# A change to a kernel

A Trainium2 kernel in Tile. Each change is traced through the code before it is run; then its result is given, and at the end why.

## The inputs

From the reference program:

~~~python
kernel_name = 'mk_gnn_resnorm_d4_gnn_r8_89de73'
~~~

The reference program's inputs, by name, type and shape:

~~~text
x: float32 [12500, 64]
src: int32 [200000]
dst: int32 [200000]
edge_type_33: int32 [200000]
edge_weight1: float32 [200000, 1]
L0_gnn_relation_emb: float32 [32, 64]
L1_gnn_msg_W: float32 [2, 64, 129]
L1_gnn_msg_b: float32 [2, 64]
L1_gnn_gru_Wih: float32 [2, 192, 64]
L1_gnn_gru_bih: float32 [2, 192]
L1_gnn_gru_Whh: float32 [2, 192, 64]
L1_gnn_gru_bhh: float32 [2, 192]
L2_gnn_W1_l: float32 [64, 16]
L2_gnn_b1: float32 [16]
L2_gnn_W1_r: float32 [64, 16]
L2_gnn_W2_l: float32 [16, 64]
L2_gnn_b2: float32 [64]
L2_gnn_W2_r: float32 [16, 64]
L3_gnn_W1_l: float32 [128, 64]
L3_gnn_b1: float32 [128]
L3_gnn_W1_r: float32 [128, 64]
L3_gnn_W2_l: float32 [64, 128]
L3_gnn_b2: float32 [64]
L3_gnn_W2_r: float32 [64, 128]
~~~

## The kernel

This version passes the check below. Parts that the changes do not touch are left out, as marked.

~~~python
from contextlib import ExitStack
import numpy as np
import concourse.bass as bass
import concourse.tile as tile
from concourse import mybir
from concourse.bass import ds
from concourse.masks import make_identity
from concourse._compat import with_exitstack
F32 = mybir.dt.float32
BF16 = mybir.dt.bfloat16
I32 = mybir.dt.int32
I16 = mybir.dt.int16
AF = mybir.ActivationFunctionType
OP = mybir.AluOpType
# ... lines 15 to 17 left out
PSUM = bass.MemoryType.PSUM
DRAM = bass.MemoryType.DRAM
P = 128
# ... lines 21 to 24 left out
NP = NB * P
LAST = N - (NB - 1) * P
EP, EJ = 125, 1600
NREL = 33
G = 7
SB = 4 * G
# ... lines 31 to 37 left out
GB = 4
XW = D + 3
HW = D + 4
MIN_NORM = 1e-15
assert EP * EJ == E and VJ * VP == NT and VP <= P and NCH * CH == NB and EJ % SCAT == 0
F16 = mybir.dt.float16
GN = 2 * P
NG = NB // 2
WC = 36
WIN = WC * P
GA = 52
RC = 9
SMP = 8
NPAY = 6
# ... lines 52 to 58 stand in the diff
RW = D + 5
HN = D + 8
assert NB == 2 * NG and NG % HG == 0 and NG % IG == 0 and WC % RC == 0 and GA >= NG and EJ % SMP == 0
@with_exitstack
def general(ctx: ExitStack, tc: tile.TileContext, ins, out: bass.AP):
    nc = tc.nc
    vec, act, pool, pe = nc.vector, nc.scalar, nc.gpsimd, nc.tensor
    tt, ts, stt, copy = vec.tensor_tensor, vec.tensor_scalar, vec.scalar_tensor_tensor, vec.tensor_copy
    const = ctx.enter_context(tc.tile_pool(name="const", bufs=1))
    dram = ctx.enter_context(tc.tile_pool(name="dram", bufs=1, space=DRAM))
# ... lines 69 to 74 left out
    def weights(name, shape):
        t = const.tile(shape, F32, name=f"w_{name}")
        nc.sync.dma_start(out=t, in_=ins[name])
        return t
    rel = const.tile([NREL, D + 2], F32, name="rel")
    nc.sync.dma_start(out=rel[:, 0:D], in_=ins["rel"])
    msg_e = const.tile([P, 2, D], F32, name="msg_e")
    nc.sync.dma_start(out=msg_e, in_=ins["msg_e"].rearrange("t k f -> k t f"))
    msg_n = const.tile([XW, 2, D], F32, name="msg_n")
    nc.sync.dma_start(out=msg_n, in_=ins["msg_n"].rearrange("t k f -> k t f"))
    gru_i = const.tile([D + 1, 2, 3 * D], F32, name="gru_i")
    nc.sync.dma_start(out=gru_i, in_=ins["gru_i"].rearrange("t k f -> k t f"))
    gru_h = const.tile([XW, 2, 3 * D], F32, name="gru_h")
    nc.sync.dma_start(out=gru_h, in_=ins["gru_h"].rearrange("t k f -> k t f"))
    s1_w = weights("s1", [XW, 32])
    s2_w = weights("s2", [33, D])
# ... lines 91 to 94 left out
    nc.sync.dma_start(out=t2_b, in_=ins["t2_b"].to_broadcast([P, D]))
    meta_s = dram.tile([P * NT, 4], F32, name="meta_s")
    meta_d = dram.tile([P * NT, 2], F32, name="meta_d")
    blk_s = dram.tile([1, NT], I32, name="blk_s")
    blk_d = dram.tile([1, NT], I32, name="blk_d")
    with ExitStack() as st:
        sp = st.enter_context(tc.tile_pool(name="sort", bufs=1))
        sw = st.enter_context(tc.tile_pool(name="sort_w", bufs=2))
# ... lines 103 to 105 left out
        before = sp.tile([P, P], F32, name="before")
        pool.affine_select(out=before, in_=ones, compare_op=OP.is_gt, fill=0.0, base=0,
# ... lines 108 to 113 left out
        for k in ("src", "dst", "etype", "eweight"):
            keys[k] = sp.tile([EP, EJ], F32 if k == "eweight" else I32, name=f"k_{k}")
            nc.sync.dma_start(out=keys[k], in_=ins[k])
# ... lines 117 to 125 left out
        for key, other, meta, w, blk in (("src", "dst", meta_s, 4, blk_s), ("dst", "src", meta_d, 2, blk_d)):
            ki = keys[key]
# ... lines 128 to 140 left out
            for b in range(NB):
                junk = sw.tile([EP, EJ], BF16, name="junk")
                ts(junk, kb, float(b), None, OP.is_equal, OP.add, accum_out=cnt[:, b : b + 1])
# ... lines 144 to 156 left out
            tt(base, end, ntf, OP.subtract)
            stt(base, base, float(P), pre, OP.mult, OP.add)
            ts(base, base, 1.0, None, OP.subtract)
            ge = sp.tile([VP, VJ, NB], F32, name="ge")
            tt(ge, tile_no.unsqueeze(2).to_broadcast([VP, VJ, NB]),
               end[:VP].unsqueeze(1).to_broadcast([VP, VJ, NB]), OP.is_ge)
# ... lines 163 to 169 left out
            for b in range(NB):
                m = sw.tile([EP, EJ], I16, name="m")
                ts(m, kb, float(b), None, OP.is_equal)
                run = sw.tile([EP, EJ], F32, name="run")
                vec.tensor_tensor_scan(run, ones_e, m, base[:, b : b + 1], OP.mult, OP.add)
                vec.copy_predicated(slot, m, run)
# ... lines 176 to 181 left out
            stt(pos, lane, float(NT), si, OP.mult, OP.add)
            with tc.For_i(0, EJ, SCAT) as j:
# ... lines 184 to 188 left out
                for c in range(SCAT):
                    s = pool.indirect_dma_start(
                        out=meta[:, :], out_offset=bass.IndirectOffsetOnAxis(ap=pc[:, c : c + 1], axis=0),
# ... lines 192 to 243 left out
    def sum_rows(table, w, meta, mw, blk):
        vec.memset(acc[:, : NB * w], 0.0)
        with ExitStack() as st:
            wp = st.enter_context(tc.tile_pool(name="sum_w", bufs=4))
            pp = st.enter_context(tc.tile_pool(name="sum_p", bufs=4, space=PSUM))
            with tc.For_i(0, NT, TI) as i:
                used.clear()
                mt, bt, ix = load_tiles(wp, meta, mw, blk, i)
                for v0 in range(0, TI, G):
# ... lines 253 to 255 left out
                    oh = wp.tile([P, G, P], F32, name="oh")
# ... lines 257 to 271 left out
        act.activation(v, v, AF.Sqrt, bias=eps, scale=1.0 / D)
# ... lines 273 to 276 left out
    with tc.tile_pool(name="c0", bufs=2) as cp:
# ... lines 278 to 290 left out
    def hyper_nodes():
        table = dram.tile([NP, D + 2], F32, name="tab_h", bufs=2)
        with tc.tile_pool(name="hn", bufs=2) as cp:
# ... lines 294 to 310 left out
    def edge_coefficients(cp, T, HS, RS, dots):
        t_hd, t_tr = dots
        def new(name, pair=False):
            return cp.tile([P, 2, SB] if pair else [P, SB], F32, name=name)
        def both(a):
            return a.unsqueeze(1).to_broadcast([P, 2, SB])
        p2, a = new("p2"), new("a")
        copy(p2, HS[:, :, D + 2])
        copy(a, HS[:, :, D + 3])
        n2, s2 = new("n2", True), new("s2", True)
# ... lines 321 to 324 left out
        q1, f, fi = new("q1"), new("f"), new("fi")
# ... lines 326 to 328 left out
        hd = new("hd", True)
# ... lines 330 to 332 left out
        sc, ni = new("sc", True), new("ni", True)
# ... lines 334 to 336 left out
        y2, xy = new("y2", True), new("xy", True)
# ... lines 338 to 341 left out
        den = new("den", True)
# ... lines 343 to 346 left out
        A, B, D1 = new("A", True), new("B", True), new("D1", True)
# ... lines 348 to 366 left out
        X2 = new("X2", True)
        ts(X2, D1, -1.0, 1.0, OP.mult, OP.add)
        den = new("den1")
# ... lines 370 to 377 left out
        m2 = new("m2")
        tt(m2, c2, D1[:, 1, :], OP.mult)
        ts(m2, m2, -1.0, 1.0, OP.mult, OP.add)
        rt = new("rt", True)
# ... lines 382 to 385 left out
        sq = new("sq", True)
        act.activation(sq, rt, AF.Sqrt)
        vec.reciprocal(sq, sq)
        proj = new("proj")
# ... lines 390 to 394 left out
        uh, ut, ur = new("uh"), new("ut"), new("ur")
# ... lines 396 to 409 left out
        den = new("den1")
# ... lines 411 to 415 left out
        wh = new("wh")
# ... lines 417 to 439 left out
        large = cp.tile([P, SB], I16, name="large")
# ... lines 441 to 453 left out
        lg = new("lg")
# ... lines 455 to 464 left out
    def hyper_hop(table):
        w = D + 2
        vec.memset(acc, 0.0)
        with ExitStack() as st:
            wp = st.enter_context(tc.tile_pool(name="hop_w", bufs=2))
            cp = st.enter_context(tc.tile_pool(name="hop_c", bufs=1))
            pp = st.enter_context(tc.tile_pool(name="hop_p", bufs=1, space=PSUM))
            with tc.For_i(0, NT, TI) as i:
                used.clear()
                mt, bt, ix = load_tiles(wp, meta_s, 4, blk_s, i)
                for s0 in range(0, TI, SB):
                    T = wp.tile([P, SB, D + 2], F32, name="T")
                    HS = wp.tile([P, SB, HW], F32, name="HS")
                    RS = wp.tile([P, SB, D + 2], F32, name="RS")
                    oh = wp.tile([P, SB, P], F32, name="oh")
                    t_hd = wp.tile([P, 2, SB], F32, name="t_hd")
                    t_tr = wp.tile([P, SB], F32, name="t_tr")
                    for g0 in range(0, SB, G):
# ... lines 483 to 498 left out
                        ph = pp.tile([P, G, HW], F32, name="ph")
                        pr = pp.tile([P, G, D + 2], F32, name="pr")
# ... lines 501 to 512 left out
                    wh, wt, wr = edge_coefficients(cp, T, HS, RS, (t_hd, t_tr))
# ... lines 514 to 534 left out
    for hop in range(2):
        hyper_hop(hyper_nodes())
        av = acc_of(D + 2)
        with tc.tile_pool(name="c1", bufs=2) as cp:
# ... lines 539 to 563 left out
    for r in range(2):
# ... lines 565 to 569 left out
        with ExitStack() as st:
            wp = st.enter_context(tc.tile_pool(name="gru_w", bufs=2))
            pp = st.enter_context(tc.tile_pool(name="gru_p", bufs=1, space=PSUM))
            for b0, n in groups():
# ... lines 574 to 589 left out
                at = wp.tile([D + 1, GB, P], F32, name="at")
# ... lines 591 to 608 left out
    with tc.tile_pool(name="c2", bufs=2) as cp:
# ... lines 610 to 613 left out
    with ExitStack() as l2:
# ... lines 615 to 618 left out
        with ExitStack() as st:
            wp = st.enter_context(tc.tile_pool(name="s1_w", bufs=2))
            pp = st.enter_context(tc.tile_pool(name="s1_p", bufs=2, space=PSUM))
# ... lines 622 to 627 left out
                py = pp.tile([P, GB, 32], F32, name="py")
# ... lines 629 to 647 left out
        with ExitStack() as st:
            wp = st.enter_context(tc.tile_pool(name="s2_w", bufs=2))
            pp = st.enter_context(tc.tile_pool(name="s2_p", bufs=2, space=PSUM))
# ... lines 651 to 656 left out
                py = pp.tile([P, GB, D], F32, name="py")
# ... lines 658 to 667 left out
    with ExitStack() as st:
        wp = st.enter_context(tc.tile_pool(name="t_w", bufs=2))
        pp = st.enter_context(tc.tile_pool(name="t_p", bufs=2, space=PSUM))
        for b0, n in groups():
# ... lines 672 to 683 left out
            ph = pp.tile([P, GB, P], F32, name="ph")
# ... lines 685 to 696 left out
    with tc.tile_pool(name="c3", bufs=2) as cp:
# ... lines 698 to 717 left out
def fast(ctx: ExitStack, tc: tile.TileContext, ins, out: bass.AP, flag):
    nc = tc.nc
    vec, act, pool, pe = nc.vector, nc.scalar, nc.gpsimd, nc.tensor
    tt, ts, stt, copy = vec.tensor_tensor, vec.tensor_scalar, vec.scalar_tensor_tensor, vec.tensor_copy
    const = ctx.enter_context(tc.tile_pool(name="const", bufs=1))
    dram = ctx.enter_context(tc.tile_pool(name="dram", bufs=1, space=DRAM))
# ... lines 724 to 729 left out
    iota_p = iota("iota_p", [P, 2], [[P, 2]], mult=1)
# ... lines 731 to 734 left out
    slc = const.tile([P, NG, NG], F16, name="slc")
    d_cols = dram.tile([P, NG, NG], F16, name="d_cols")
    wgt = dram.tile([P, NG, NG], F32, name="wgt")
    hop_rows = dram.tile([NG, NS, 3, HG, P], F16, name="hop_rows")
# ... lines 739 to 742 left out
    with ExitStack() as st:
        sp = st.enter_context(tc.tile_pool(name="sort", bufs=1))
        begin = sp.tile([1, NG], I32, name="begin")
        with ExitStack() as pre:
            sw = pre.enter_context(tc.tile_pool(name="list", bufs=1))
# ... lines 748 to 762 left out
            at = sw.tile([1, NG], F32, name="at")
# ... lines 764 to 783 left out
        wp = st.enter_context(tc.tile_pool(name="bk_w", bufs=2))
        pp = st.enter_context(tc.tile_pool(name="bk_p", bufs=1, space=PSUM))
# ... lines 786 to 796 left out
        later = fixed("later", [WC, WC, P], BF16)
# ... lines 798 to 808 left out
        for b in range(NG):
            at = nc.sync.value_load(begin[0:1, b : b + 1], min_val=0, max_val=EP * EJ - WIN)
# ... lines 811 to 825 left out
            pr = pp.tile([P, WC // RC, 512], F32, name="pr")
# ... lines 827 to 874 left out
            if k == IG - 1:
                bs = slice(b + 1 - IG, b + 1)
                nc.sync.dma_start(out=wgt[:, :, bs], in_=ws)
                for i, r in enumerate((hr[:NG], hr[NG:], yr)):
                    nc.sync.dma_start(out=hop_rows[:, b // IG, i, :, :], in_=r)
# ... lines 880 to 885 left out
        ts(sums[:, 0:1], high, float(P), None, OP.is_gt)
# ... lines 887 to 889 left out
        both = fixed("both", [1, 2], F32)
        copy(both, pf)
        ts(both[:, 1:2], both[:, 1:2], float(EP * EJ), None, OP.not_equal)
        tt(both[:, 0:1], both[:, 0:1], both[:, 1:2], OP.add)
        copy(flag, both[:, 0:1])
    def rows(t):
        return t.rearrange("(b p) w -> p b w", p=P)
    x_in = ins["x"]
# ... lines 898 to 906 left out
    def split(cp, o, x, w):
# ... lines 908 to 910 left out
        tt(r, x, o[:, :, 0:w], OP.subtract)
        act.copy(o[:, :, w : 2 * w], r)
        tt(o[:, :, 2 * w : 3 * w], r, o[:, :, w : 2 * w], OP.subtract)
    def layer_norm(cp, o, y):
# ... lines 915 to 918 left out
        tt(y, y, s.unsqueeze(2).to_broadcast([P, n, D]), OP.subtract)
# ... lines 920 to 923 left out
        act.activation(v, v, AF.Sqrt, bias=eps, scale=1.0 / D)
        vec.reciprocal(v, v)
        tt(o, y, v.unsqueeze(2).to_broadcast([P, n, D]), OP.mult)
# ... lines 927 to 931 left out
    hk = hops.enter_context(tc.tile_pool(name="hop_k", bufs=1))
    HE = slice(3, 3 + D)
    iota_r = hk.tile([P, GN, HG], F16, name="iota_r")
    pool.iota(iota_r, pattern=[[1, GN], [0, HG]], base=0, channel_multiplier=0, allow_small_or_imprecise_dtypes=True)
    relx = hk.tile([P, TW], BF16, name="relx")
    iota_f = hk.tile([P, 1], F32, name="iota_f")
    nident = hk.tile([P, P], BF16, name="nident")
    ts(nident, ident, -1.0, None, OP.mult)
    tabx = hk.tile([P, NB, 3 * TW], BF16, name="tabx")
    with ExitStack() as st:
        cp = st.enter_context(tc.tile_pool(name="c0", bufs=2))
        rel = cp.tile([P, 1, TW], F32, name="rel", bufs=1)
        vec.memset(rel, 0.0)
        nc.sync.dma_start(out=rel[:NREL, 0, 3:], in_=ins["rel"])
# ... lines 946 to 949 left out
        ts(n_rel, rel[:, 0, 1:2], MIN_NORM**2, None, OP.max)
        act.activation(rel[:, 0, 0:1], n_rel, AF.Sqrt)
        vec.reciprocal(rel[:, 0, 2:3], rel[:, 0, 0:1])
        rx = cp.tile([P, 1, 3 * TW], BF16, name="rx", bufs=1)
        split(cp, rx, rel, TW)
        vec.memset(relx, 0.0)
        for i in range(3):
            nc.sync.dma_start(out=relx[i * NREL : (i + 1) * NREL, :], in_=rx[:NREL, 0, i * TW : (i + 1) * TW])
        copy(iota_f, iota_p[:, 0:1])
        for at, by in ((NREL, NREL), (2 * NREL, NREL), (3 * NREL, 1000)):
            n_rel = cp.tile([P, 1], F32, name="n_rel")
            ts(n_rel, iota_p[:, 0:1], float(at), -float(by), OP.is_ge, OP.mult)
            tt(iota_f, iota_f, n_rel, OP.add)
    def hyper_nodes(res):
        table = dram.tile([NP, TW], F32, name="tab_h", bufs=2)
        heads = dram.tile([NP, 3 * RW], BF16, name="heads", bufs=2)
        with tc.tile_pool(name="hn", bufs=2) as cp:
            H = cp.tile([P, NB, HN], F32, name="H", bufs=1)
            for c, cs in chunks():
                t = cp.tile([P, CH, D], F32, name="t")
                if res is None:
                    load_x(t, c)
                    copy(H[:, cs, HE], t)
                else:
                    nc.sync.dma_start(out=t, in_=rows(res)[:, cs, :])
# ... lines 975 to 979 left out
            ts(s, H[:, :, 1], MIN_NORM**2, None, OP.max)
            n = cp.tile([P, NB], F32, name="n", bufs=1)
            act.activation(n, s, AF.Sqrt)
            copy(H[:, :, 0], n)
            act.activation(s, n, AF.Tanh)
            vec.reciprocal(n, n)
            copy(H[:, :, 2], n)
            nc.sync.dma_start(out=rows(table), in_=H[:, :, 0:TW])
# ... lines 988 to 994 left out
            ts(s, s, MIN_NORM, None, OP.max)
            copy(H[:, :, D + 6], s)
            vec.reciprocal(s, s)
            copy(H[:, :, D + 7], s)
            for c, cs in chunks():
                hx = cp.tile([P, CH, 3 * RW], BF16, name="hx")
                split(cp, hx, H[:, cs, 3:], RW)
                split(cp, tabx[:, cs, :], H[:, cs, 0:TW], TW)
                nc.sync.dma_start(out=rows(heads)[:, cs, :], in_=hx)
        return table, heads
    def mean_direction(cp, o, t, cs):
        tt(o, t, dinv[:, cs].unsqueeze(2).to_broadcast([P, CH, D]), OP.mult)
        q = cp.tile([P, CH, D], F32, name="q")
        act.activation(q, o, AF.Square)
        s = cp.tile([P, CH], F32, name="md_s")
        vec.tensor_reduce(s, q, AX.X, OP.add)
        ts(s, s, 1e-24, None, OP.max)
# ... lines 1012 to 1152 stand in the diff
            wp = st.enter_context(tc.tile_pool(name="hop_w", bufs=2))
            cp = st.enter_context(tc.tile_pool(name="hop_c", bufs=1))
            pp = st.enter_context(tc.tile_pool(name="hop_p", bufs=2, space=PSUM))
            st.enter_context(tc.manual_schedule(engines={PE, DVE, mybir.EngineType.Activation, mybir.EngineType.Pool}))
            head, T, HS, RS, cols, coef, wx, mx, ps, gen, pm, oh = ({} for _ in range(12))
            def front(n):
                k, g = divmod(n, NS)
                if g == 0:
                    head[k] = wp.tile([P, 2, 3 * RW], BF16, name="hx")
                    nc.sync.dma_start(out=head[k], in_=rows(heads)[:, 2 * k : 2 * k + 2, :])
                    if extra:
                        wk = wp.tile([P, NG], F32, name="wk")
                        nc.sync.dma_start(out=wk, in_=wgt[:, k, :])
                        wx[k] = wp.tile([P, NG, 4], BF16, name="wx", bufs=4)
                        pool.tensor_copy(wx[k][:, :, 0], wk)
                        pool.tensor_tensor(wk, wk, wx[k][:, :, 0], OP.subtract)
# ... lines 1169 to 1201 stand in the diff
                act.copy(HS[n], ph)
                act.copy(T[n], pt)
                act.copy(RS[n], pr)
            def dots(n):
                k, g = divmod(n, NS)
                s = slice(g * HG, (g + 1) * HG)
                if g == 0:
                    cols[k] = (wp.tile([P, 2, HT, 3], F32, name="nn"), wp.tile([P, HT, 5], F32, name="hc"),
                               wp.tile([P, 2, HT], F32, name="hd"), wp.tile([P, HT], F32, name="t_tr"))
                nn, hc, hd, t_tr = cols[k]
# ... lines 1212 to 1215 left out
                q = wp.tile([P, 3, HG, D], F32, name="q", bufs=1)
# ... lines 1217 to 1219 left out
                for i, o in enumerate((hd[:, 0, s], hd[:, 1, s], t_tr[:, s])):
                    vec.tensor_reduce(o, q[:, i], AX.X, OP.add)
                    yield
            def weigh_tails(n):
                k, g = divmod(n, NS)
                c = coef[k][1][:, g * HG : (g + 1) * HG].unsqueeze(2).to_broadcast([P, HG, D])
                tt(T[n][:, :, 3:], T[n][:, :, 3:], c, OP.mult)
                yield
            def weigh(n, rels):
                k, g = divmod(n, NS)
                x = RS[n][:, :, 3:] if rels else HS[n][:, :, 0:D]
                for t in range(HG):
                    act.mul(x[:, t, :], x[:, t, :], coef[k][2 * rels][:, g * HG + t : g * HG + t + 1])
            def add(n):
                pm[n] = pp.tile([P, HG, D], F32, name="pm")
                for i, x in enumerate((HS[n][:, :, 0:D], RS[n][:, :, 3:], T[n][:, :, 3:])):
                    pe.matmul(pm[n], ident, x, start=i == 0, stop=i == 2, skip_group_check=True)
                del HS[n], T[n], RS[n]
            def part(n, i):
                if i == 0:
                    mx[n] = wp.tile([P, HG, w], BF16, name="mx")
                x = pm[n] if i == 2 else pm[n].bitcast(BF16).rearrange("p g (d h) -> p g d h", h=2)[:, :, :, 1]
                act.activation(mx[n][:, :, i * D : (i + 1) * D], x, AF.Relu)
            def less(n, i):
                pe.matmul(pm[n], nident, mx[n][:, :, i * D : (i + 1) * D], start=False, stop=True, skip_group_check=True)
            def onehots(n):
                k, g = divmod(n, NS)
# ... lines 1247 to 1255 stand in the diff
                    ps[k] = pp.tile([P, 2, w], F32, name="ps", bufs=1)
                for t in range(HG):
                    for q in range(2):
                        pe.matmul(ps[k][:, q, :], oh[n][:, q * P : (q + 1) * P, t], mx[n][:, t, :],
                                  start=g + t + q == 0, stop=g * HG + t == HT - 1, skip_group_check=True)
                del mx[n], pm[n], oh[n]
            def finish(k):
                parts = wp.tile([P, 2, w], F32, name="parts", bufs=1)
# ... lines 1264 to 1269 left out
                ks = slice(2 * k, 2 * k + 2)
                nc.sync.dma_start(out=rows(res)[:, ks, :], in_=t)
                if extra:
                    x = parts[:, :, 3 * D :]
                    pool.tensor_tensor(x[:, :, 1], x[:, :, 1], x[:, :, 2], OP.add)
                    pool.tensor_tensor(wc[:, ks, 0], x[:, :, 0], x[:, :, 1], OP.add)
                    pool.tensor_copy(wc[:, ks, 1], x[:, :, 3])
            def chain(*gens):
# ... lines 1278 to 1298 stand in the diff
            for s in range(n_all + lag_m + 3):
                def has(lag):
                    return 0 <= s - lag < n_all
                fr = front(s) if has(0) else None
                def more():
                    if fr is not None:
                        next(fr, None)
# ... lines 1306 to 1312 stand in the diff
                    bulk.append(onehots(s - lag_m))
                if has(lag_d):
                    bulk.append(dots(s - lag_d))
                if has(lag_m + 2) and (s - lag_m - 2) % NS == NS - 1:
                    bulk.append(finish((s - lag_m - 2) // NS))
                bulk = chain(*bulk)
                k, g = divmod(s - lag_d - NS, NS)
                if 0 <= k < NG and g < len(PLAN):
                    if g == 0:
                        gen[k] = edge_coefficients(cp, *cols[k])
                    for _ in phases(k, *PLAN[g]):
                        next(bulk, None)
                for _ in bulk:
# ... lines 1326 to 1330 left out
                    weigh(s - lag_w, 0)
                if has(lag_m):
                    part(s - lag_m, 1)
                more()
                if has(lag_m):
                    less(s - lag_m, 1)
                if has(lag_w):
# ... lines 1338 to 1343 stand in the diff
                if has(lag_w):
                    add(s - lag_w)
            assert not (gen or pm or mx or HS)
    res = None
# ... lines 1348 to 1354 stand in the diff
    hops.close()
    keep = ctx.enter_context(tc.tile_pool(name="keep", bufs=1))
    def weights(name, shape):
        t = keep.tile(shape, F32, name=f"w_{name}")
        nc.sync.dma_start(out=t, in_=ins[name])
        return t
    msg_e = keep.tile([P, 2, D], F32, name="msg_e")
    nc.sync.dma_start(out=msg_e, in_=ins["msg_e"].rearrange("t k f -> k t f"))
    msg_n = keep.tile([XW, 2, D], F32, name="msg_n")
    nc.sync.dma_start(out=msg_n, in_=ins["msg_n"].rearrange("t k f -> k t f"))
    gru_i = keep.tile([D + 1, 2, 3 * D], F32, name="gru_i")
    nc.sync.dma_start(out=gru_i, in_=ins["gru_i"].rearrange("t k f -> k t f"))
    gru_h = keep.tile([XW, 2, 3 * D], F32, name="gru_h")
    nc.sync.dma_start(out=gru_h, in_=ins["gru_h"].rearrange("t k f -> k t f"))
    s1_w = weights("s1", [XW, 32])
    s2_w = weights("s2", [33, D])
# ... lines 1371 to 1374 left out
    nc.sync.dma_start(out=t2_b, in_=ins["t2_b"].to_broadcast([P, D]))
    X = keep.tile([P, NB, XW], F32, name="X")
    H = keep.tile([P, NB, XW], F32, name="H")
    with tc.tile_pool(name="c1", bufs=2) as cp:
        for c, cs in chunks():
# ... lines 1380 to 1384 left out
            nc.sync.dma_start(out=r, in_=rows(res)[:, cs, :])
            e = cp.tile([P, CH, D], F32, name="e")
            mean_direction(cp, e, r, cs)
            stt(e, e1, 0.5, e, OP.mult, OP.add)
            stt(e, t, 0.25, e, OP.mult, OP.add)
# ... lines 1390 to 1394 left out
    tabs = ctx.enter_context(tc.tile_pool(name="tabs", bufs=1))
    PG = 2 * HG
    iota_r = tabs.tile([P, GN, PG], F16, name="iota_r")
    pool.iota(iota_r, pattern=[[1, GN], [0, PG]], base=0, channel_multiplier=0, allow_small_or_imprecise_dtypes=True)
    dlc = tabs.tile([P, NG, NG], F16, name="dlc")
    nc.sync.dma_start(out=dlc, in_=d_cols)
    acc = tabs.tile([P, NB, D + 1], F32, name="acc")
    xs = tabs.tile([P, NB, 3 * D], BF16, name="xs")
    def table_of(x, w):
        with tc.tile_pool(name="split", bufs=2) as cp:
            for c, cs in chunks():
                split(cp, xs[:, cs, :], x[:, cs, :], w)
    def sum_pass(name, g_rows, s_cols, w, extra=0):
        wx = 3 * w + extra
        nj = min(HG, 512 // wx)
        with ExitStack() as st:
            wp = st.enter_context(tc.tile_pool(name=f"{name}_w", bufs=2))
            pp = st.enter_context(tc.tile_pool(name=f"{name}_p", bufs=2, space=PSUM))
            with tc.For_i(0, NG, IG) as i:
                sc = wp.tile([P, IG, NG], F16, name="sc", bufs=1)
                copy(sc, s_cols[:, ds(i, IG), :])
                parts = wp.tile([P, IG, 2, wx], F32, name="parts", bufs=1)
                pend, jobs = [], []
                def scatter(last=False):
                    while len(pend) > (0 if last else 1):
                        js, gb = pend.pop(0)
# ... lines 1421 to 1426 left out
                def flush():
# ... lines 1428 to 1430 left out
                    pend.append((list(jobs), gb))
                    jobs.clear()
                    scatter()
                for k in range(IG):
                    ps = pp.tile([P, 2, wx], F32, name="ps")
                    for j0 in range(0, NG, PG):
                        n = min(PG, NG - j0)
                        row = wp.tile([P, PG, P], F16, name="row", bufs=4)
                        nc.sync.dma_start(out=row[:, :n, :], in_=g_rows[ds(i + k, 1), j0 : j0 + n, :].rearrange(
                            "o g p -> o (g p)").to_broadcast([P, n * P]))
                        o = wp.tile([P, 2, PG, P], BF16, name="o")
                        for q in range(2):
                            ts(o[:, q, :n, :], row[:, :n, :], iota_p[:, q : q + 1], None, OP.is_equal)
                        s = wp.tile([P, GN, PG], BF16, name="s")
                        tt(s[:, :, :n], iota_r[:, :, :n], sc[:, k, j0 : j0 + n].unsqueeze(1).to_broadcast([P, GN, n]),
                           OP.is_equal)
                        for j in range(j0, j0 + n):
                            if not jobs:
                                pg = pp.tile([P, nj, wx], F32, name="pg", bufs=4)
                            for q in range(2):
                                pe.matmul(pg[:, len(jobs), :], o[:, q, j - j0, :], xs[:, 2 * j + q, 0:wx],
                                          start=q == 0, stop=q == 1)
                            jobs.append((k, j, s, ps))
# ... lines 1454 to 1462 left out
                if extra:
# ... lines 1464 to 1466 left out
    for r in range(2):
        cur = X if r == 0 else H
        table_of(cur[:, :, 0:D], D)
        sum_pass(f"gs{r}", d_rows, slc, D)
        av = acc[:, :NB, 0:D]
        with ExitStack() as st:
            wp = st.enter_context(tc.tile_pool(name="gru_w", bufs=2))
            pp = st.enter_context(tc.tile_pool(name="gru_p", bufs=1, space=PSUM))
            for b0, n in groups():
# ... lines 1476 to 1478 left out
                tt(u[:, :n, D:], cur[:, bs, 0:D], cur[:, bs, D + 1 : D + 2].to_broadcast([P, n, D]), OP.mult)
# ... lines 1480 to 1491 left out
                at = wp.tile([D + 1, GB, P], F32, name="at")
# ... lines 1493 to 1510 left out
    with tc.tile_pool(name="c2", bufs=2) as cp:
# ... lines 1512 to 1515 left out
    with ExitStack() as l2:
# ... lines 1517 to 1519 left out
        with ExitStack() as st:
            wp = st.enter_context(tc.tile_pool(name="s1_w", bufs=2))
            pp = st.enter_context(tc.tile_pool(name="s1_p", bufs=2, space=PSUM))
# ... lines 1523 to 1528 left out
                py = pp.tile([P, GB, 32], F32, name="py")
# ... lines 1530 to 1548 left out
        with ExitStack() as st:
            wp = st.enter_context(tc.tile_pool(name="s2_w", bufs=2))
            pp = st.enter_context(tc.tile_pool(name="s2_p", bufs=2, space=PSUM))
# ... lines 1552 to 1557 left out
                py = pp.tile([P, GB, D], F32, name="py")
# ... lines 1559 to 1566 left out
    with ExitStack() as st:
        wp = st.enter_context(tc.tile_pool(name="t_w", bufs=2))
        pp = st.enter_context(tc.tile_pool(name="t_p", bufs=2, space=PSUM))
        for b0, n in groups():
# ... lines 1571 to 1582 left out
            ph = pp.tile([P, GB, P], F32, name="ph")
# ... lines 1584 to 1595 left out
    with tc.tile_pool(name="c3", bufs=2) as cp:
# ... lines 1597 to 1634 left out
def kernel(**inputs):
# ... lines 1636 to 1638 left out
    arrays, ins = {}, {}
    for name, a in _layout(inputs).items():
        a = np.ascontiguousarray(a)
        arrays[f"in_{name}_dram"] = a
        ins[name] = nc.dram_tensor(f"in_{name}_dram", a.shape, mybir.dt.from_np(a.dtype), kind="ExternalInput").ap()
# ... lines 1644 to 1648 left out
~~~

## The check

Each version is built for the chip and then run in the instruction-level simulator with its race detector on. The run must end, and the outputs must be finite and agree with the reference within bounds. A version can fail by a data race, a semaphore race, a deadlock, NaN or inf, wrong values, a read of memory that it has not written, or a refusal by the build. The simulator fills memory that was never written with NaN and refuses most reads of bytes that still belong to an earlier tile. Tile gives a tile its slot at its first write; tiles of one tag take their slots in the order in which the code first writes them, while other ready work may be reordered; a deadlock over slots is found when the kernel is built. The race detector takes semaphore waits and drains, with what follows from them, as order. Queue order serves between TensorE's matmuls and transposes, except in the row-tile case below; on another engine it does not order a compute instruction's write after an earlier compute instruction's read, whatever the distance. It also counts as data races, when nothing orders them, two engines on one PSUM bank and 32-partition quadrant, reads included; two matmuls from different row tiles of one tiling mode into one bank and quadrant; and two Pool instructions in which different Q7 cores both read or both write the same 16 partitions, the cores being counted from each operand's start partition. A wait on an engine's compute instruction covers its earlier compute instructions. Most reads of SBUF or PSUM bytes last written under another tensor's name are refused, padding included.

## Change 1, to the kernel above

~~~diff
--- before.py
+++ after.py
@@ -52,7 +52,7 @@
 HG = 7
 HT = NG
 NS = HT // HG
-PLAN = ((1, 99), (1, 22), (1, 99), (1, 24), (1, 99), (2, 99))
+PLAN = ((1, 99), (1, 20), (1, 99), (1, 24), (1, 99), (2, 99))
 RING = NS + len(PLAN) + 3
 IG = 7
 TW = D + 3
@@ -1012,141 +1012,174 @@
         act.activation(s, s, AF.Sqrt)
         vec.reciprocal(s, s)
         tt(o, o, s.unsqueeze(2).to_broadcast([P, CH, D]), OP.mult)
+    def in_order(todo):
+        def part(a):
+            return a.tensor.name, a.offset, a.offset + sum((n - 1) * s for s, n in a.ap[1:])
+        def meet(xs, ys):
+            return any(p[0] == q[0] and p[1] <= q[2] and q[1] <= p[2] for p in map(part, xs) for q in map(part, ys))
+        n = len(todo)
+        needs = [[i for i in range(j) if meet(todo[i][2], todo[j][3] + todo[j][2]) or meet(todo[i][3], todo[j][2])]
+                 for j in range(n)]
+        depth = [1] * n
+        for j in reversed(range(n)):
+            for i in needs[j]:
+                depth[i] = max(depth[i], depth[j] + 1)
+        at, res = {}, []
+        while len(res) < n:
+            can = [j for j in range(n) if j not in at and all(i in at for i in needs[j])]
+            late = {j: max((at[i] for i in needs[j]), default=-9) for j in can}
+            j = max(can, key=lambda j: (todo[j][1], min(len(res) - late[j], 3), depth[j], -j))
+            at[j] = len(res)
+            res.append(todo[j][0:2])
+        return res
     def edge_coefficients(cp, nn, hc, hd, t_tr):
+        todo = [[]]
         def new(name, pair=False):
             return cp.tile([P, 2, HT] if pair else [P, HT], F32, name=name)
         def both(a):
             return a.unsqueeze(1).to_broadcast([P, 2, HT])
+        def wait():
+            todo.append([])
+        def later(do, on_act=False):
+            def record(out, *args, **kw):
+                ins = [a for a in args if isinstance(a, bass.AP)]
+                todo[-1].append((lambda: do(out, *args, **kw), on_act, [out], ins))
+            return record
+        tt, ts, stt = later(vec.tensor_tensor), later(vec.tensor_scalar), later(vec.scalar_tensor_tensor)
+        reciprocal, activation = later(vec.reciprocal), later(act.activation, True)
+        copy_predicated = later(vec.copy_predicated)
         n2, s2, ni = nn[:, :, :, 0], nn[:, :, :, 1], nn[:, :, :, 2]
         p2, a, q1, f0, fi = (hc[:, :, k] for k in range(5))
-        w = new("w", True)
-        yield tt(w, n2, both(fi), OP.mult)
+        w = new("w1", True)
+        tt(w, n2, both(fi), OP.mult)
         sc = new("sc", True)
-        act.activation(sc, w, AF.Tanh)
-        yield tt(hd, hd, both(a), OP.mult)
-        yield "wait"
-        yield tt(sc, sc, ni, OP.mult)
+        activation(sc, w, AF.Tanh)
+        tt(hd, hd, both(a), OP.mult)
+        wait()
+        tt(sc, sc, ni, OP.mult)
         y2, xy = new("y2", True), new("xy", True)
-        yield tt(y2, sc, sc, OP.mult)
-        yield tt(y2, y2, s2, OP.mult)
-        yield stt(xy, sc, 2.0, hd, OP.mult, OP.mult)
+        tt(y2, sc, sc, OP.mult)
+        tt(y2, y2, s2, OP.mult)
+        stt(xy, sc, 2.0, hd, OP.mult, OP.mult)
         den = new("den", True)
-        yield tt(den, y2, both(p2), OP.mult)
-        yield stt(den, xy, 1.0, den, OP.add, OP.add)
-        yield ts(den, den, MIN_NORM, None, OP.max)
-        yield vec.reciprocal(den, den)
+        tt(den, y2, both(p2), OP.mult)
+        stt(den, xy, 1.0, den, OP.add, OP.add)
+        ts(den, den, MIN_NORM, None, OP.max)
+        reciprocal(den, den)
         A, B, N1 = new("A", True), new("B", True), new("N1", True)
-        yield stt(A, xy, 1.0, y2, OP.add, OP.add)
-        yield tt(A, A, den, OP.mult)
-        yield tt(den, den, both(q1), OP.mult)
-        yield tt(B, den, sc, OP.mult)
-        yield stt(N1, y2, 1.0, den, OP.subtract, OP.mult)
+        stt(A, xy, 1.0, y2, OP.add, OP.add)
+        tt(A, A, den, OP.mult)
+        tt(den, den, both(q1), OP.mult)
+        tt(B, den, sc, OP.mult)
+        stt(N1, y2, 1.0, den, OP.subtract, OP.mult)
         u, z = new("u"), new("z")
-        w = new("w", True)
-        yield tt(w, hd, B, OP.mult)
-        yield tt(u, A[:, 1, :], p2, OP.mult)
-        yield tt(u, u, w[:, 1, :], OP.add)
-        yield tt(u, u, A[:, 0, :], OP.mult)
-        yield tt(z, A[:, 1, :], w[:, 0, :], OP.mult)
-        yield tt(u, u, z, OP.add)
-        yield tt(z, B[:, 0, :], B[:, 1, :], OP.mult)
-        yield tt(z, z, t_tr, OP.mult)
-        yield tt(u, u, z, OP.add)
-        yield ts(u, u, 2.0, 1.0, OP.mult, OP.add)
+        w = new("w2", True)
+        tt(w, hd, B, OP.mult)
+        tt(u, A[:, 1, :], p2, OP.mult)
+        tt(u, u, w[:, 1, :], OP.add)
+        tt(u, u, A[:, 0, :], OP.mult)
+        tt(z, A[:, 1, :], w[:, 0, :], OP.mult)
+        tt(u, u, z, OP.add)
+        tt(z, B[:, 0, :], B[:, 1, :], OP.mult)
+        tt(z, z, t_tr, OP.mult)
+        tt(u, u, z, OP.add)
+        ts(u, u, 2.0, 1.0, OP.mult, OP.add)
         X2 = new("X2", True)
-        yield ts(X2, N1, 1.0, None, OP.add)
-        den = new("den1")
-        yield tt(den, X2[:, 0, :], X2[:, 1, :], OP.mult)
-        yield tt(den, den, u, OP.add)
-        yield ts(den, den, MIN_NORM, None, OP.max)
-        yield vec.reciprocal(den, den)
+        ts(X2, N1, 1.0, None, OP.add)
+        den = new("dena")
+        tt(den, X2[:, 0, :], X2[:, 1, :], OP.mult)
+        tt(den, den, u, OP.add)
+        ts(den, den, MIN_NORM, None, OP.max)
+        reciprocal(den, den)
         rt = new("rt", True)
-        yield tt(z, N1[:, 0, :], N1[:, 1, :], OP.mult)
-        yield stt(z, z, -1.0, den, OP.mult, OP.mult)
-        yield ts(rt[:, 0, :], z, 1.0, MIN_NORM**2, OP.add, OP.max)
-        yield stt(z, t_tr, 2.0, s2[:, 0, :], OP.mult, OP.add)
-        yield tt(z, z, s2[:, 1, :], OP.add)
-        yield ts(rt[:, 1, :], z, 1e-24, None, OP.max)
+        tt(z, N1[:, 0, :], N1[:, 1, :], OP.mult)
+        stt(z, z, -1.0, den, OP.mult, OP.mult)
+        ts(rt[:, 0, :], z, 1.0, MIN_NORM**2, OP.add, OP.max)
+        stt(z, t_tr, 2.0, s2[:, 0, :], OP.mult, OP.add)
+        tt(z, z, s2[:, 1, :], OP.add)
+        ts(rt[:, 1, :], z, 1e-24, None, OP.max)
         sq = new("sq", True)
-        act.activation(sq, rt, AF.Sqrt)
-        yield tt(u, u, X2[:, 1, :], OP.add)
-        yield "wait"
-        yield vec.reciprocal(sq, sq)
+        activation(sq, rt, AF.Sqrt)
+        tt(u, u, X2[:, 1, :], OP.add)
+        wait()
+        reciprocal(sq, sq)
         proj = new("proj")
-        yield ts(proj, sq[:, 0, :], 1.0 - 0.004, 1.0, OP.mult, OP.min)
-        yield tt(den, den, proj, OP.mult)
+        ts(proj, sq[:, 0, :], 1.0 - 0.004, 1.0, OP.mult, OP.min)
+        tt(den, den, proj, OP.mult)
         cc = new("cc", True)
-        yield tt(cc[:, 0, :], u, den, OP.mult)
-        yield tt(cc[:, 1, :], N1[:, 0, :], den, OP.mult)
-        yield tt(A, A, cc, OP.mult)
+        tt(cc[:, 0, :], u, den, OP.mult)
+        tt(cc[:, 1, :], N1[:, 0, :], den, OP.mult)
+        tt(A, A, cc, OP.mult)
         uh = new("uh")
-        yield tt(uh, A[:, 0, :], A[:, 1, :], OP.subtract)
+        tt(uh, A[:, 0, :], A[:, 1, :], OP.subtract)
         U = new("U", True)
-        yield tt(U, B, cc, OP.mult)
-        yield tt(proj, proj, proj, OP.mult)
+        tt(U, B, cc, OP.mult)
+        tt(proj, proj, proj, OP.mult)
         m2 = new("m2")
-        yield tt(m2, rt[:, 0, :], proj, OP.mult)
+        tt(m2, rt[:, 0, :], proj, OP.mult)
         e = new("e")
-        w = new("w", True)
-        yield tt(w, U, hd, OP.mult)
-        yield tt(e, uh, p2, OP.mult)
-        yield tt(e, e, w[:, 0, :], OP.add)
-        yield tt(e, e, w[:, 1, :], OP.subtract)
-        yield ts(e, e, -2.0, 1.0, OP.mult, OP.add)
-        den = new("den1")
-        yield tt(den, p2, m2, OP.mult)
-        yield tt(den, den, e, OP.add)
-        yield ts(den, den, MIN_NORM, None, OP.max)
-        yield vec.reciprocal(den, den)
-        yield tt(e, e, m2, OP.add)
+        w = new("w3", True)
+        tt(w, U, hd, OP.mult)
+        tt(e, uh, p2, OP.mult)
+        tt(e, e, w[:, 0, :], OP.add)
+        tt(e, e, w[:, 1, :], OP.subtract)
+        ts(e, e, -2.0, 1.0, OP.mult, OP.add)
+        den = new("denb")
+        tt(den, p2, m2, OP.mult)
+        tt(den, den, e, OP.add)
+        ts(den, den, MIN_NORM, None, OP.max)
+        reciprocal(den, den)
+        tt(e, e, m2, OP.add)
         wh = cp.tile([P, HT], F32, name="wh", bufs=2)
-        yield tt(wh, q1, uh, OP.mult)
-        yield tt(wh, wh, e, OP.subtract)
-        w = new("w", True)
-        yield tt(w, U, both(q1), OP.mult)
-        yield tt(hd, hd, w, OP.mult)
-        yield tt(e, hd[:, 0, :], hd[:, 1, :], OP.subtract)
-        yield tt(z, wh, p2, OP.mult)
-        yield stt(z, e, 2.0, z, OP.mult, OP.add)
-        yield tt(z, z, wh, OP.mult)
-        yield tt(y2, w, w, OP.mult)
-        yield tt(y2, y2, s2, OP.mult)
-        yield tt(z, z, y2[:, 0, :], OP.add)
-        yield tt(e, w[:, 0, :], w[:, 1, :], OP.mult)
-        yield tt(e, e, t_tr, OP.mult)
-        yield stt(e, e, -2.0, y2[:, 1, :], OP.mult, OP.add)
-        yield tt(z, z, e, OP.add)
-        yield tt(z, z, den, OP.mult)
-        yield tt(z, z, den, OP.mult)
+        tt(wh, q1, uh, OP.mult)
+        tt(wh, wh, e, OP.subtract)
+        w = new("w4", True)
+        tt(w, U, both(q1), OP.mult)
+        tt(hd, hd, w, OP.mult)
+        tt(e, hd[:, 0, :], hd[:, 1, :], OP.subtract)
+        tt(z, wh, p2, OP.mult)
+        stt(z, e, 2.0, z, OP.mult, OP.add)
+        tt(z, z, wh, OP.mult)
+        tt(y2, w, w, OP.mult)
+        tt(y2, y2, s2, OP.mult)
+        tt(z, z, y2[:, 0, :], OP.add)
+        tt(e, w[:, 0, :], w[:, 1, :], OP.mult)
+        tt(e, e, t_tr, OP.mult)
+        stt(e, e, -2.0, y2[:, 1, :], OP.mult, OP.add)
+        tt(z, z, e, OP.add)
+        tt(z, z, den, OP.mult)
+        tt(z, z, den, OP.mult)
         f = new("f")
-        yield tt(e, den, q1, OP.mult)
-        yield stt(e, m2, 1.0, e, OP.subtract, OP.mult)
+        tt(e, den, q1, OP.mult)
+        stt(e, m2, 1.0, e, OP.subtract, OP.mult)
         large = cp.tile([P, HT], I16, name="large")
-        yield ts(large, e, 1.0, 0.25, OP.add, OP.is_gt)
-        yield ts(e, e, 1.0, None, OP.add)
-        yield vec.copy_predicated(z, large, e)
-        yield ts(z, z, MIN_NORM**2, None, OP.max)
+        ts(large, e, 1.0, 0.25, OP.add, OP.is_gt)
+        ts(e, e, 1.0, None, OP.add)
+        copy_predicated(z, large, e)
+        ts(z, z, MIN_NORM**2, None, OP.max)
         n = new("n")
-        act.activation(n, z, AF.Sqrt)
-        yield tt(f, f0, den, OP.mult)
-        yield tt(wh, wh, a, OP.mult)
-        yield "wait"
-        yield vec.reciprocal(z, n)
-        yield tt(f, f, z, OP.mult)
+        activation(n, z, AF.Sqrt)
+        tt(f, f0, den, OP.mult)
+        tt(wh, wh, a, OP.mult)
+        wait()
+        reciprocal(z, n)
+        tt(f, f, z, OP.mult)
         lg = new("lg", True)
-        yield ts(n, n, 1.0 - 1e-7, None, OP.min)
-        act.activation(lg[:, 0, :], n, AF.Ln, bias=1.0)
-        act.activation(lg[:, 1, :], n, AF.Ln, bias=1.0, scale=-1.0)
-        yield "wait"
-        yield tt(z, lg[:, 0, :], lg[:, 1, :], OP.subtract)
-        yield stt(f, z, 0.5, f, OP.mult, OP.mult)
-        yield tt(wh, wh, f, OP.mult)
-        yield tt(w, w, both(f), OP.mult)
+        ts(n, n, 1.0 - 1e-7, None, OP.min)
+        activation(lg[:, 0, :], n, AF.Ln, bias=1.0)
+        activation(lg[:, 1, :], n, AF.Ln, bias=1.0, scale=-1.0)
+        wait()
+        tt(z, lg[:, 0, :], lg[:, 1, :], OP.subtract)
+        stt(f, z, 0.5, f, OP.mult, OP.mult)
+        tt(wh, wh, f, OP.mult)
+        tt(w, w, both(f), OP.mult)
         wtr = cp.tile([P, 2, HT], F32, name="wtr", bufs=2)
-        yield stt(wtr[:, 0, :], sq[:, 1, :], 1e-7, w[:, 0, :], OP.mult, OP.add)
-        yield stt(wtr[:, 1, :], sq[:, 1, :], 1e-7, w[:, 1, :], OP.mult, OP.subtract)
-        return wh, wtr[:, 0, :], wtr[:, 1, :]
-    def hyper_hop(heads, extra, res):
+        stt(wtr[:, 0, :], sq[:, 1, :], 1e-7, w[:, 0, :], OP.mult, OP.add)
+        stt(wtr[:, 1, :], sq[:, 1, :], 1e-7, w[:, 1, :], OP.mult, OP.subtract)
+        return [in_order(p) for p in todo], (wh, wtr[:, 0, :], wtr[:, 1, :])
+    by_node = [dram.tile([NG * NS // 2 + 1, P, 5, HG, P], BF16, name=f"by_node{i}") for i in range(2)]
+    by_edge = dram.tile([NG * NS, P, GN, HG], BF16, name="by_edge")
+    def hyper_hop(heads, extra, res, first):
         w = 3 * D + extra
         n_all = NG * NS
         with ExitStack() as st:
@@ -1169,33 +1202,35 @@
                         pool.tensor_copy(wx[k][:, :, 1], wk)
                         pool.tensor_tensor(wx[k][:, :, 2], wk, wx[k][:, :, 1], OP.subtract)
                         pool.memset(wx[k][:, :, 3], 1.0)
-                row = wp.tile([P, 3, HG, P], F16, name="row")
-                nc.sync.dma_start(out=row, in_=hop_rows[k : k + 1, g].rearrange("a f b p -> a (f b p)").to_broadcast(
-                    [P, 3 * HG * P]))
-                o0 = wp.tile([P, 2, HG, P], BF16, name="o0")
-                ts(o0, row[:, 0:2], iota_p[:, 0:1], None, OP.is_equal)
-                o1 = wp.tile([P, 2, HG, P], BF16, name="o1")
-                ts(o1, row[:, 0:2], iota_p[:, 1:2], None, OP.is_equal)
-                o2 = wp.tile([P, HG, P], BF16, name="o2")
-                ts(o2, row[:, 2], iota_f, None, OP.is_equal)
+                o = wp.tile([P, 5, HG, P], BF16, name="o", bufs=2 if first else 3)
+                if first:
+                    row = wp.tile([P, 3, HG, P], F16, name="row")
+                    nc.sync.dma_start(out=row, in_=hop_rows[k : k + 1, g].rearrange(
+                        "a f b p -> a (f b p)").to_broadcast([P, 3 * HG * P]))
+                    ts(o[:, 0:2], row[:, 0:2], iota_p[:, 0:1], None, OP.is_equal)
+                    ts(o[:, 2:4], row[:, 0:2], iota_p[:, 1:2], None, OP.is_equal)
+                    ts(o[:, 4], row[:, 2], iota_f, None, OP.is_equal)
+                    nc.sync.dma_start(out=by_node[n % 2][n // 2], in_=o)
+                else:
+                    nc.sync.dma_start(out=o, in_=by_node[n % 2][n // 2])
                 ph = pp.tile([P, HG, RW], F32, name="ph")
                 pt = pp.tile([P, HG, TW], F32, name="pt")
                 pr = pp.tile([P, HG, TW], F32, name="pr", bufs=1)
                 yield
                 for t in range(HG):
-                    for q, o in ((0, o0), (1, o1)):
+                    for q in range(2):
                         for i in range(3):
-                            pe.matmul(ph[:, t, :], o[:, 0, t, :], head[k][:, q, i * RW : (i + 1) * RW],
+                            pe.matmul(ph[:, t, :], o[:, 2 * q, t, :], head[k][:, q, i * RW : (i + 1) * RW],
                                       start=q + i == 0, stop=q + i == 3)
                 yield
                 for t in range(HG):
-                    for q, o in ((0, o0), (1, o1)):
+                    for q in range(2):
                         for i in range(3):
-                            pe.matmul(pt[:, t, :], o[:, 1, t, :], tabx[:, 2 * (g * HG + t) + q, i * TW : (i + 1) * TW],
+                            pe.matmul(pt[:, t, :], o[:, 2 * q + 1, t, :], tabx[:, 2 * (g * HG + t) + q, i * TW : (i + 1) * TW],
                                       start=q + i == 0, stop=q + i == 3)
                 yield
                 for t in range(HG):
-                    pe.matmul(pr[:, t, :], o2[:, t, :], relx, start=True, stop=True)
+                    pe.matmul(pr[:, t, :], o[:, 4, t, :], relx, start=True, stop=True)
                 HS[n] = wp.tile([P, HG, RW], F32, name="HS", bufs=RING)
                 T[n] = wp.tile([P, HG, TW], F32, name="T", bufs=RING)
                 RS[n] = wp.tile([P, HG, TW], F32, name="RS", bufs=RING)
@@ -1247,9 +1282,13 @@
                 s = slice(g * HG, (g + 1) * HG)
                 if extra:
                     pool.tensor_copy(mx[n][:, :, 3 * D :], wx[k][:, s, :])
-                oh[n] = wp.tile([P, GN, HG], BF16, name="oh")
-                tt(oh[n], iota_r, slc[:, k, s].unsqueeze(1).to_broadcast([P, GN, HG]), OP.is_equal)
-                yield
+                oh[n] = wp.tile([P, GN, HG], BF16, name="oh", bufs=2 if first else 3)
+                if first:
+                    tt(oh[n], iota_r, slc[:, k, s].unsqueeze(1).to_broadcast([P, GN, HG]), OP.is_equal)
+                    yield
+                    nc.sync.dma_start(out=by_edge[n], in_=oh[n])
+                else:
+                    nc.sync.dma_start(out=oh[n], in_=by_edge[n])
             def scatter(n):
                 k, g = divmod(n, NS)
                 if g == 0:
@@ -1278,21 +1317,28 @@
                 for g in gens:
                     yield from g
             def phases(k, waits, limit):
+                todo, c = gen[k]
                 n = 0
-                while k in gen and n < limit:
-                    try:
-                        r = next(gen[k])
-                    except StopIteration as e:
-                        coef[k] = e.value
-                        del gen[k]
-                        return
-                    if r == "wait":
+                while todo and n < limit:
+                    if not todo[0]:
+                        todo.pop(0)
                         waits -= 1
                         if waits == 0:
-                            return
+                            break
+                        for do in behind:
+                            do()
+                        behind.clear()
+                        continue
+                    do, on_act = todo[0].pop(0)
+                    if on_act:
+                        behind.append(do)
                     else:
+                        do()
                         n += 1
                         yield
+                if not todo:
+                    coef[k] = c
+                    del gen[k]
             lag_d = 2
             lag_w = lag_d + NS + len(PLAN)
             lag_m = lag_w + 2
@@ -1306,7 +1352,7 @@
                 more()
                 if has(lag_m):
                     part(s - lag_m, 0)
-                bulk = []
+                bulk, behind = [], []
                 if has(lag_w):
                     bulk.append(weigh_tails(s - lag_w))
                 if has(lag_m):
@@ -1338,6 +1384,8 @@
                     weigh(s - lag_w, 1)
                 if has(lag_m):
                     part(s - lag_m, 2)
+                for do in behind:
+                    do()
                 more()
                 if has(lag_m + 1):
                     scatter(s - lag_m - 1)
@@ -1348,7 +1396,7 @@
     for hop in range(2):
         table, heads = hyper_nodes(res)
         res = dram.tile([NP, D], F32, name="res", bufs=2)
-        hyper_hop(heads, 0 if hop else 4, res)
+        hyper_hop(heads, 0 if hop else 4, res, hop == 0)
         if hop == 0:
             ts(dinv, wc[:, :, 1], 1.0, None, OP.max)
             vec.reciprocal(dinv, dinv)
~~~

### Trace

1. The diff, hunk by hunk.
 - `PLAN`: second limit 22 to 20; six entries stay, so `RING` and `lag_w` keep their values.
 - `in_order`: new host-side sort of a recorded list.
 - `edge_coefficients`: records closures into parts split at `wait()`. `w` becomes `w1`..`w4`, `den1` becomes `dena`/`denb`; it returns lists and three coefficient views.
 - DRAM tiles `by_node0`, `by_node1`, `by_edge`; `hyper_hop` gains `first`.
 - `front`: `o0`, `o1`, `o2` become one `o` `[P, 5, HG, P]`, stored in hop 0 and loaded in hop 1; matmul indices follow.
 - `onehots`: `oh` is stored in hop 0 and loaded in hop 1.
 - `phases`, `behind`: activations are deferred to a wait or to a point after `part(s - lag_m, 2)`.
 - The call passes `hop == 0`.

2. Sizes. `HG = 7`, `NS = HT // HG`, `NG % HG == 0`. The six plan entries are reached through `divmod(s - lag_d - NS, NS)`, so NS must be at least 6; with `GA >= NG` and GA = 52, NG = 49 and NS = 7. Hence n_all = 343, lag_d = 2, lag_w = 15, lag_m = 17.

3. Does the sort keep every dependency? `needs` has i before j if i's output meets j's inputs or output, or i's inputs meet j's output: RAW, WAW and WAR. `copy_predicated(z, large, e)` keeps old z where unmasked; z is its output, so the WAW term orders it after z's earlier writer. `ts(large, e, ...)` before `ts(e, e, 1.0, ...)` is held by WAR. `part` spans offset to last free element: `rt[:, 0, :]` is 0..48 and `rt[:, 1, :]` 49..97, disjoint, while the whole `rt` meets both. Strided `nn` views overlap falsely, but are only read. A broadcast step of 0 adds nothing to the span.
 The filter `isinstance(a, bass.AP)` must also catch whole tiles such as `w`. The printed uses (`.unsqueeze`, `.bitcast`, direct operands) are those of an access pattern; the class definition is not printed.

4. Does deferring an activation put it behind an op that overwrites its operands? Part 0: `activation(sc, w, AF.Tanh)`, the other later op writes `hd`. Part 1: `activation(sq, rt, ...)`, then only `u`. Part 2: `activation(n, z, ...)`, then `f` and `wh`. Part 3: two Ln ops read `n` into `lg`, with nothing after them. Source-earlier ops that touch those operands are in `needs` and so are popped earlier. No DVE op in the same part reads an activation's result. No bulk op touches these buffers. Closed by those lists.

5. Does `phases` finish each k at the right step? DVE counts: part 0 has 2, part 1 has 35, part 2 has 45, part 3 has 3, part 4 has 6.
 - g = 0, (1, 99): 2 ops, empty list popped, waits 0, break; Tanh is emitted at step end.
 - g = 1, (1, 20): 20 ops of part 1, 15 remain.
 - g = 2: 15 ops, pop, break; Sqrt has been emitted by step end.
 - g = 3, (1, 24): 24 ops of part 2, 21 remain.
 - g = 4: 21 ops, pop, break.
 - g = 5, (2, 99): 3 ops, pop, waits 1, the Ln pair is flushed, 6 ops, pop, waits 0, break.
 Then `todo` is empty, so `coef[k] = c` and `del gen[k]`. If it finished early, `gen[k]` would raise at a later g; it does not. The closure sees the `behind` rebound each trip because the name is a local of `hyper_hop`.

6. Timing against users. For k = 0 the coefficients run at s = 9..14; `weigh(0)` comes at s = 15. The last `dots` of k = 0, n = 6, is at s = 8. k = 1 calls `edge_coefficients` at s = 16, after k = 0 has been emitted, so single-buffer tags such as `z` or `w3` have only finished users behind them. `wh` and `wtr` have two slots: k = 0 is read to s = 21, k = 2 begins at s = 23. `cols` for k = 2 are first written at s = 16, after the last read at 13. No slot cycle follows: every wait points to an earlier emitted instruction.

7. Is the merged one-hot indexed right? `ts(o[:, 0:2], row[:, 0:2], iota_p[:, 0:1])` fills 0 = head q0, 1 = tail q0; the next fills 2 = head q1, 3 = tail q1; 4 holds the relation. The matmuls use `2 * q` for `ph`, `2 * q + 1` for `pt`, and 4 for `pr`. Accumulation flags and PSUM tiles are unchanged, so the groups behave as before.

8. Are DRAM bytes written before hop 1 reads them? n = 0 goes to `by_node0[0]`, n = 171 to `by_node1[85]`, n = 342 to `by_node0[171]`; the first dimension is 343 // 2 + 1 = 172, so 171 fits. `by_edge[n]` covers 0..342. The last `onehots(342)` is at s = 359; the loop runs to s = 362. Each loaded slab is fully written, under the same tile name and with the same shape. The Trainium skill's DMA page says that queue order does not order a read after an earlier DMA's write; the completion wait does. These are tracked pool tiles, as `res` and `heads` are, so that wait is generated.

9. SBUF reuse around the DMAs. In hop 0, `o` has two slots; n = 2's DVE write follows n = 0's matmuls and its store by tracked WAR. In hop 1 the load of `o` for n = 3 follows the matmuls of n = 0. `oh` is loaded at s = n + 17 and read by `scatter(n)` at n + 18, with three slots. `onehots` remains a generator, since a `yield` stands in it, and `for _ in bulk` drains it.

10. Space. `o` is 5·7·128·2 = 8960 B, equal to 3584 + 3584 + 1792, so hop 0 grows only in `hop_c`: 3·392 + 196 = 1372 B before padding. Hop 1 adds one `o` and one `oh`, 8960 + 3584 = 12544 B, and drops two `row`s, 10752 B, besides `wk` and `wx`. The total cannot be formed from the printed lines. DRAM grows by roughly 197 MB twice and 157 MB; the Trainium skill gives 24 GiB per core pair.

11. Operand legality: all one-hot compares go SBUF to SBUF on DVE, those into `o` with a `[P, 1]` scalar as before; no Pool or PSUM operand is new. The DMAs are plain copies with equal dtypes, from the sync queue.

12. Weighing. The riskiest new access is hop 1's load from `by_node[n % 2][n // 2]`, closed by the matching hop 0 store and tile tracking. Next is the deferred ACT work, closed by step 4. What remains is the unseen space total and the AP test on whole tiles. The forecast is a pass.

Verdict before the run: it passes the check (chance of passing: 87 in 100).

### Result

The version passed the check. It also gave the right result on a Trainium2 chip.

## Why change 1 passed

A near version read memory that it had not written, or went out of bounds:

~~~text
RuntimeError: Attempt to read data for sbuf tensor lg_13552 (id: 891) accessed memory that's uninitialized
~~~

From that version to this one:

~~~diff
--- before.py
+++ after.py
@@ -1326,4 +1326,7 @@
                         if waits == 0:
                             break
+                        for do in behind:
+                            do()
+                        behind.clear()
                         continue
                     do, on_act = todo[0].pop(0)
~~~

The easiest place to break is the last `PLAN` entry, `(2, 99)`: one call of `phases` crosses a part boundary. Its first part defers two activations, `activation(lg[:, 0, :], n, AF.Ln, bias=1.0)` and the one into `lg[:, 1, :]`; `if on_act: behind.append(do)` stores them without emitting them. The empty part is then popped, `waits` falls from 2 to 1, and the next part opens with `tt(z, lg[:, 0, :], lg[:, 1, :], OP.subtract)`, emitted in the same call. The general flush, `for do in behind: do()` after `part(s - lag_m, 2)`, comes only after the whole call.

The flush at the popped part, with `behind.clear()`, emits both Ln operations before that subtract. Tile then has a writer to order the read behind. The earlier entries allow one wait each and stop at it or, for `(1, 20)` and `(1, 24)`, at their limit before it, so for them the later flush is early enough.

The near version lacks exactly this flush. Its message names `lg` as uninitialized memory; the reading instruction is not named, but likely it is this subtract, the first reader of `lg` in the printed code. The rule comes from the message and the check: most reads of bytes never written are refused. The deferral comes from the code.

The trace in hindsight. Step 5 decided it: "pop, waits 1, the Ln pair is flushed, 6 ops". Its counts of 2, 35, 45, 3 and 6 recount correctly. Step 2's "NG = 49 and NS = 7" was a guess: NG = 42 with NS = 6 meets the same printed conditions, and the defining lines are left out, so the sizes and step times built on 49 share that doubt. Step 12 ranked a different access above the deferred Ln pair, though the near run failed on `lg`. The result settles the space total step 10 left open and, since outputs agreed, gives no sign that `isinstance(a, bass.AP)` misses whole tiles, the doubt in step 3.

To carry over. When a change records instructions and emits one engine's share later, check each call that crosses a part boundary: the deferred writers must be emitted before the next part's first reader, as with `lg` under the `(2, 99)` entry.
